# A change to a kernel

A Trainium2 kernel in raw Bass. Each change is traced through the code before it is run; then its result is given, and at the end why.

## The inputs

The reference program's inputs, by name, type and shape:

~~~text
x: float32 [1250, 512]
src: int32 [20000]
dst: int32 [20000]
edge_attr_4: float32 [20000, 4]
edge_attr_8: float32 [20000, 8]
edge_type_2: int32 [20000]
edge_weight: float32 [20000]
L0_gnn_W_up0: float32 [128, 128]
L0_gnn_W_up1: float32 [128, 128]
L0_gnn_W_mlp1: float32 [8, 64]
L0_gnn_W_mlp2: float32 [64, 64]
L0_gnn_W_mlp3: float32 [64, 64]
L0_gnn_W_mlp4: float32 [64, 512]
L0_gnn_W_out0: float32 [256, 128]
L0_gnn_W_out1: float32 [256, 128]
L1_gnn_W_gcn: float32 [512, 128]
L1_gnn_b_gcn: float32 [128]
L1_gnn_W_fc: float32 [512, 128]
L1_gnn_b_fc: float32 [512]
L2_gnn_W_self: float32 [512, 512]
L2_gnn_b_self: float32 [512]
L2_gnn_W_neigh: float32 [512, 512]
L2_gnn_b_neigh: float32 [512]
L3_gnn_basis1: float32 [30, 512, 512]
L3_gnn_att1: float32 [2, 30]
L3_gnn_gate_w1: float32 [2, 512, 1]
L3_gnn_root1: float32 [512, 512]
L3_gnn_bias1: float32 [512]
L3_gnn_basis2: float32 [30, 512, 512]
L3_gnn_att2: float32 [2, 30]
L3_gnn_gate_w2: float32 [2, 512, 1]
L3_gnn_root2: float32 [512, 512]
L3_gnn_bias2: float32 [512]
~~~

## The kernel

This version passes the check below. Parts that the changes do not touch are left out, as marked.

~~~python
import concourse.bass as bass
from concourse import mybir
from concourse.alu_op_type import AluOpType as ALU
from contextlib import ExitStack
import math
F32 = mybir.dt.float32
# ... lines 7 to 12 stand in the diff
MUL = 128
P = 125
NP = 128
NT = -(-NODES // NP)
NALL = NT * NP
TAIL = NODES - (NT - 1) * NP
ET = EDGES // P
EH = ET // 2
W = 32
WPAD = NODES + W
BODY = 8
TURNS = ET // BODY
HID, RB = 64, 8
FC = D // 128
BASES, REL = 30, 2
SILU_2MOM = 1.679177
SPANS = [(0, 512), (512, 1024), (1024, 1280)]
IC = 8
def gnn_program(nc, A, out):
    ctx = ExitStack()
    with ctx:
        def sem(name):
# ... lines 35 to 40 stand in the diff
            v = arena[0:rows, off:off + words]
            return v if dt == F32 else v.bitcast(dt)
        class Region:
            def __init__(self, lo, hi):
                self.at, self.hi = lo, hi
            def take(self, words, rows=128, dt=F32):
                off = self.at
                self.at += words + (words & 1)
                assert self.at <= self.hi, (self.at, self.hi)
                return at(off, words, rows, dt)
        SMALL = 2200
        AWORDS = NT * WPAD
        R1, R2 = SMALL, SMALL + AWORDS
        R3 = SMALL + 2 * AWORDS
        small = Region(0, SMALL)
        ident = small.take(128)
        onesM = small.take(128)
# ... lines 58 to 63 stand in the diff
        mv = small.take(NT * 2).rearrange("p (n s) -> p n s", n=NT)
        vare = small.take(NT)
        sd = small.take(NT)
        rs = small.take(NT)
        nt1 = small.take(NT)
        nt2 = small.take(NT)
        bgcn = small.take(1)
        brow = small.take(D, 1)
        brow2 = small.take(D, 1)
        AT = at(R1, AWORDS).rearrange("p (c n) -> p c n", c=NT)
        CNT = at(R2, AWORDS, 128, I16).rearrange("p (c n) -> p c n", c=NT)
        accT = at(R3, 8 * WPAD).rearrange("p (b n) -> p b n", b=8)
        edge = Region(R3 + 8 * WPAD, WORDS)
        rel = edge.take(ET, P)
        srcT = edge.take(ET, P)
        idx = edge.take(ET, 128, I32)
        yT = edge.take(4 * ET, P).rearrange("p (t m) -> p t m", m=4)
        valT = edge.take(5 * ET // 2, P, BF16).rearrange("p (t m) -> p t m", m=5)
        edge_mark = edge.at
        hD = nc.dram_tensor("h_scratch", (TURNS, 128, 4 * P), F32, kind="Internal").ap()
        upD = nc.dram_tensor("up_scratch", (NODES, D), F32, kind="Internal").ap()
        wD = nc.dram_tensor("w_scratch", (2, REL * 4, 128, D), F32, kind="Internal").ap()
        def transpose_nodes(tag, xs, xT, cols):
            t_pe, t_ev = sem(tag + "_tr"), sem(tag + "_ev")
            with nc.Block() as block:
                @block.tensor
                def _(pe):
                    for n in range(NT):
                        if n >= 2:
                            pe.wait_ge(t_ev, n - 1)
                        for c in range(FC):
                            last = pe.transpose(bank[n % 2][:, c * NP:(c + 1) * NP], cols(xs[:, n], c), ident)
                        last.then_inc(t_pe, 1)
                @block.vector
                def _(dve):
                    for n in range(NT):
                        dve.wait_ge(t_pe, n + 1)
                        dve.tensor_copy(xT[:, :, n * NP:(n + 1) * NP],
                                        bank[n % 2][:, 0:FC * NP].rearrange("p (c x) -> p c x", c=FC)).then_inc(t_ev, 1)
        def load_nodes(sp, xs, cleared, loaded):
            whole = (NT - 1) * NP
            sp.dma_start(xs[:, 0:NT - 1], A["x"][0:whole].rearrange("(n p) f -> p n f", p=NP)).then_inc(loaded, 16)
            sp.wait_ge(cleared, 1)
            sp.dma_start(xs[0:TAIL, NT - 1], A["x"][whole:NODES]).then_inc(loaded, 16)
        def plain_cols(x, c):
            return x[:, c * 128:(c + 1) * 128]
        def norm_nodes(tag, xs):
            d, a = sem(tag + "_d"), sem(tag + "_a")
            with nc.Block() as block:
                @block.vector
                def _(dve):
# ... lines 115 to 119 left out
                    for n in range(NT):
                        dve.bn_stats(stats[:, n], xs[:, n]).then_inc(d, 1)
# ... lines 122 to 134 left out
                    for n in range(NT):
                        dve.tensor_scalar(xs[:, n], xs[:, n], mv[:, n, 0:1], nt2[:, n:n + 1],
                                          ALU.subtract, ALU.mult).then_inc(d, 1)
                @block.scalar
                def _(act):
                    act.wait_ge(d, 2 * NT + 1)
                    act.activation(sd, vare, ACT.Sqrt).then_inc(a, 1)
        ph = Region(R1, R2)
# ... lines 143 to 159 left out
        ph = Region(R1 + CLEARED * WPAD, R2)
        stage = [ph.take(IC // 4 * D).rearrange("p (k o) -> p k o", o=D) for _ in range(2)]
        ph = Region(R2, R3)
# ... lines 163 to 169 left out
        ph = Region(R3, R3 + 8 * WPAD)
        FT = ph.take(ET * RB, P).rearrange("p (c s h j) -> p c s h j", s=4, h=2, j=RB)
# ... lines 172 to 178 left out
        ph = Region(edge_mark, WORDS)
        bas = [ph.take(IC * D, 4 * BASES) for _ in range(3)]
        e_ld = sem("e_ld"); e_cst = sem("e_cst"); e_dve = sem("e_dve"); e_tr = sem("e_tr")
        e_bc = sem("e_bc"); e_q = sem("e_q"); e_done = sem("e_done"); e_bcr = sem("e_bcr"); e_z = sem("e_z")
        m_ld = sem("m_ld"); m_z = sem("m_z"); m_t = sem("m_t"); m_f = sem("m_f"); m_mm = sem("m_mm"); m_h = sem("m_h")
        m_st = [sem(f"m_st{q}") for q in range(4)]
        b_ld = [sem(f"b_ld{k}") for k in range(3)]
        b_c = sem("b_c"); b_z = sem("b_z"); b_at = sem("b_at"); b_mm = sem("b_mm"); b_ev = sem("b_ev")
        b_st = [sem("b_st0"), sem("b_st1")]
        u_z = sem("u_z"); u_ld = sem("u_ld"); u_tr = sem("u_tr"); u_te = sem("u_te"); u_mm = sem("u_mm"); u_ev = sem("u_ev")
        u_st = [sem("u_st0"), sem("u_st1")]
# ... lines 190 to 195 left out
        NB = 128 // IC
# ... lines 197 to 202 left out
        with nc.Block() as block:
            @block.sync
            def _(sp):
                sp.dma_start(ident, A["ident"]).then_inc(e_ld, 16)
                for q, name in enumerate(("src", "dst", "edge_type_2")):
                    sp.dma_start(Li[:, q], A[name].rearrange("(b p x) -> p b x", b=2, p=EH)).then_inc(e_ld, 16)
                sp.dma_start(Lq[:, 3], A["edge_weight"].rearrange("(b p x) -> p b x", b=2, p=EH)).then_inc(e_ld, 16)
                sp.dma_start(Lf, A["edge_attr_8"].rearrange("(b p x) j -> p b (x j)", b=2, p=EH)).then_inc(e_ld, 16)
                sp.dma_start(La, A["edge_attr_4"].rearrange("(b p x) j -> p b (x j)", b=2, p=EH)).then_inc(e_ld, 16)
                sp.dma_start(mask, A["mask4"]).then_inc(b_c, 16)
                sp.dma_start(attp[:, 0:2], A["att1_rep"]).then_inc(b_c, 16)
                sp.dma_start(attp[:, 2:4], A["att2_rep"]).then_inc(b_c, 16)
                def store(u):
                    layer, c = u // NB, u % NB
# ... lines 217 to 220 left out
                for u in range(2 * NB):
                    if u >= 3:
                        sp.wait_ge(b_mm, (u - 2) * KB)
                    layer, c = u // NB, u % NB
                    v = A[f"L3_gnn_basis{layer + 1}"].rearrange("b (q i) o -> (b q) (i o)", q=4)
                    sp.dma_start(bas[u % 3], v[:, c * IC * D:(c + 1) * IC * D]).then_inc(b_ld[u % 3], 16)
# ... lines 227 to 233 left out
            def _(pool):
                pool.memset(onesM, 1.0).then_inc(e_cst, 1)
                pool.memset(onesr, 1.0).then_inc(e_cst, 1)
                pool.memset(zero, 0.0).then_inc(e_cst, 1)
                pool.memset(idx, 0).then_inc(e_cst, 1)
                pool.iota(iota32, pattern=[[1, W]], base=0, channel_multiplier=0,
                          allow_small_or_imprecise_dtypes=True).then_inc(e_cst, 1)
                for w in layer_w:
                    pool.memset(w, 0.0).then_inc(m_z, 1)
                pool.memset(attL, 0.0).then_inc(b_z, 1)
                pool.memset(xs0[:, NT - 1], 0.0).then_inc(u_z, 1)
                pool.wait_ge(m_z, 3)
                for half in range(2):
                    k, c = slice(half * RB, (half + 1) * RB), slice(half * HID, (half + 1) * HID)
                    pool.dma_start(W1b[k, c], A["L0_gnn_W_mlp1"]).then_inc(m_ld, 16)
                    pool.dma_start(W2b[c, c], A["L0_gnn_W_mlp2"]).then_inc(m_ld, 16)
                    pool.dma_start(W3b[c, c], A["L0_gnn_W_mlp3"]).then_inc(m_ld, 16)
                load_nodes(pool, xs0, u_z, u_ld)
                pool.dma_start(wup[:, 0], A["L0_gnn_W_up0"]).then_inc(u_ld, 16)
                pool.dma_start(wup[:, 1], A["L0_gnn_W_up1"]).then_inc(u_ld, 16)
                pool.wait_ge(e_done, 1)
                pool.memset(AT[:, 0:CLEARED], 0.0).then_inc(e_z, 1)
            @block.vector
            def _(dve):
# ... lines 258 to 275 left out
                for k in range(6):
# ... lines 277 to 279 left out
                    for s, (_, j, step) in enumerate(quantities[6 * g:6 * g + 6]):
                        src = bank[k][0:P, s * EH:(s + 1) * EH]
                        if step == RB:
                            dst = FT[:, b * TURNS // 2:(b + 1) * TURNS // 2, :, :, j].rearrange("p c s h -> p c h s")
                            src = src.rearrange("p (c h s) -> p c h s", h=2, s=4)
                        elif step == 4:
                            dst = yT[:, ts, j]
                        else:
                            dst = misc[:, j, ts]
# ... lines 289 to 426 left out
            def _(act):
                for g in range(GROUPS):
                    for layer in range(3):
                        for q in range(4):
# ... lines 431 to 433 left out
                            act.activation(layer_out[layer][:, q], bank[2 + q][:, 0:4 * P], ACT.Silu,
                                           scale=scales[layer]).then_inc(m_h, 1)
# ... lines 436 to 450 left out
        edge.at = edge_mark
# ... lines 452 to 460 left out
        ring = edge.take(BODY, 128, I32)
# ... lines 462 to 491 left out
        with nc.Block() as block:
            @block.sync
            def _(sp):
                for half in range(2):
                    sp.dma_start(W4[half * HID:(half + 1) * HID], A["L0_gnn_W_mlp4"]).then_inc(w4_ld, 16)
                def load(turn, j):
                    half = slice(j // 4 * HID, (j // 4 + 1) * HID)
                    src = hD[turn] if isinstance(turn, int) else hD[bass.ds(turn, 1)].rearrange("a p x -> (a p) x")
                    sp.dma_start(hS[half, j % 4], src[half, j % 4 * P:(j % 4 + 1) * P]).then_inc(h_ld[j], 16)
                for j in range(BODY):
                    load(0, j)
                with sp.Fori(0, TURNS - 1) as i:
                    for j in range(BODY):
                        sp.wait_ge(tpw_ready, i * BODY + j + 1)
                        load(i + 1, j)
            @block.scalar
            def _(act):
                act.activation(cnt_words[:, CSPLIT:], zero.to_broadcast([128, AWORDS - CSPLIT]), ACT.Copy).then_inc(z, 1)
                act.activation(at(R3, 8 * WPAD), zero.to_broadcast([128, 8 * WPAD]), ACT.Copy).then_inc(z, 1)
            @block.gpsimd
            def _(pool):
# ... lines 513 to 520 left out
                def onehots(p, t, ready, eqs, n):
# ... lines 522 to 527 left out
                    pool.tensor_tensor(Sy[p], e.unsqueeze(1).to_broadcast([P, 4, W]),
                                       y.unsqueeze(2).to_broadcast([P, 4, W]), ALU.mult).then_inc(ready, 1)
                    pool.tensor_tensor(Sw[p][:, 0:3 * W].rearrange("p (m w) -> p m w", m=3),
                                       e.unsqueeze(1).to_broadcast([P, 3, W]),
                                       v[:, 0:3].unsqueeze(2).to_broadcast([P, 3, W]), ALU.mult).then_inc(ready, 1)
                    pool.tensor_tensor(Sw[p][:, 3 * W:5 * W].rearrange("p (w r) -> p w r", r=2),
                                       e.unsqueeze(2).to_broadcast([P, W, 2]),
                                       v[:, 3:5].unsqueeze(1).to_broadcast([P, W, 2]), ALU.mult).then_inc(ready, 1)
                def turn(i, last, look):
                    for j in range(BODY):
# ... lines 538 to 544 left out
                        if not last:
                            pool.wait_ge(prod_done, t + 2)
                            pool.sem_inc(passed, 1)
                            pool.tensor_copy(ring[:, j:j + 1], idx[:, bass.ds(t + BODY, 1)]).then_inc(ring_done, 1)
                            pool.wait_ge(ring_done, t + 1)
                            pool.sem_inc(passed, 1)
# ... lines 551 to 556 left out
            def _(dve):
                dve.sem_inc(prod_done, 1)
                dve.sem_inc(acc_done, 2)
                dve.sem_inc(x_acc, 1)
                dve.memset(cnt_words[:, 0:CSPLIT], 0.0).then_inc(z, 1)
                dve.wait_ge(z, 6)
                def products(turn, j):
# ... lines 564 to 571 left out
                    dve.tensor_tensor(M[p][:, 2:8].rearrange("p (b m) u -> p b m u", b=2),
                                      tp[:, 2:4].unsqueeze(2).to_broadcast([P, 2, 3, MUL]),
                                      g[:, MUL:].rearrange("p (m u) -> p m u", m=3).unsqueeze(1).to_broadcast([P, 2, 3, MUL]),
                                      ALU.mult).then_inc(prod_done, 1)
# ... lines 576 to 587 left out
                def settle(i, j, look):
# ... lines 589 to 598 left out
                    if look:
                        with dve.If(further > 0):
                            with dve.Fori(0, further) as k:
                                dve.wait_ge(acc_done, t + 3)
                                dve.wait_ge(x_acc, seen + k + 1)
                                dve.tensor_tensor(relx[:, 0:1], rel[:, col], wsteps[:, bass.ds(k, 1)], ALU.add).then_inc(x_rel, 1)
# ... lines 605 to 621 left out
            def _(pe):
                pe.sem_inc(visit_done, 2)
# ... lines 624 to 665 left out
        xs = at(R3 + 8 * WPAD, NT * D).rearrange("p (n f) -> p n f", n=NT)
        ph = Region(R3 + 8 * WPAD + NT * D, WORDS)
        wout = ph.take(4 * 128).rearrange("p (q n) -> p q n", q=4)
        o_z = sem("o_z"); o_ld = sem("o_ld"); o_w = sem("o_w"); o_mm = sem("o_mm"); o_ev = sem("o_ev")
        with nc.Block() as block:
            @block.sync
            def _(sp):
                load_nodes(sp, xs, o_z, o_ld)
                sp.dma_start(wout[:, 0:2], A["L0_gnn_W_out0"].rearrange("(q p) n -> p q n", q=2)).then_inc(o_ld, 16)
                sp.dma_start(wout[:, 2:4], A["L0_gnn_W_out1"].rearrange("(q p) n -> p q n", q=2)).then_inc(o_ld, 16)
            @block.gpsimd
            def _(pool):
                pool.memset(xs[:, NT - 1], 0.0).then_inc(o_z, 1)
            @block.tensor
            def _(pe):
                pe.wait_ge(o_w, 1)
                for n in range(NT):
                    if n >= 2:
                        pe.wait_ge(o_ev, 2 * (n - 1))
                    ns = slice(n * NP, (n + 1) * NP)
                    for q in range(4):
                        first, second = (0, 7) if q == 0 else (q, 3 + q)
                        o = bank[n % 2][:, q * 128:(q + 1) * 128]
                        pe.matmul(o, accT[:, first, ns], wout[:, 0 if q == 0 else 2], start=True, stop=False)
                        last = pe.matmul(o, accT[:, second, ns], wout[:, 1 if q == 0 else 3], start=False, stop=True)
                    last.then_inc(o_mm, 1)
            @block.vector
            def _(dve):
                dve.wait_ge(o_ld, 64)
                dve.tensor_scalar(wout[:, 1], wout[:, 1], 1.0 / math.sqrt(3.0), None, ALU.mult).then_inc(o_w, 1)
                c = SILU_2MOM / math.sqrt(HID) / math.sqrt(2 * MUL) / 10.0
                for n in range(NT):
                    dve.wait_ge(o_mm, n + 1)
                    b = bank[n % 2][:, :]
                    dve.scalar_tensor_tensor(xs[:, n, 0:MUL], b[:, 0:MUL], c, xs[:, n, 0:MUL], ALU.mult, ALU.add).then_inc(o_ev, 1)
                    v = xs[:, n, MUL:].rearrange("p (u m) -> p m u", m=3)
                    dve.scalar_tensor_tensor(v, b[:, MUL:].rearrange("p (m u) -> p m u", m=3), c, v,
                                             ALU.mult, ALU.add).then_inc(o_ev, 1)
        norm_nodes("n0", xs)
        xT = at(R3, FC * NALL).rearrange("p (c n) -> p c n", c=FC)
        xnT = at(R3 + FC * NALL, FC * NALL).rearrange("p (c n) -> p c n", c=FC)
        transpose_nodes("t1", xs, xT, plain_cols)
        ph = Region(R3 + 8 * WPAD + NT * D, WORDS)
        wg = ph.take(FC * 128).rearrange("p (c n) -> p c n", c=FC)
        wf = ph.take(FC * 128).rearrange("p (c n) -> p c n", c=FC)
        wfT = ph.take(D)
        xw = ph.take(NT * 128).rearrange("p (n f) -> p n f", n=NT)
# ... lines 713 to 718 stand in the diff
                sp.dma_start(wg, A["L1_gnn_W_gcn"].rearrange("(c p) n -> p c n", c=FC)).then_inc(g_ld, 16)
                sp.dma_start(wf, A["L1_gnn_W_fc"].rearrange("(c p) n -> p c n", c=FC)).then_inc(g_ld, 16)
                sp.dma_start(bgcn, A["L1_gnn_b_gcn"].rearrange("(p a) -> p a", a=1)).then_inc(g_ld, 16)
                sp.dma_start(brow, A["L1_gnn_b_fc"].rearrange("(a n) -> a n", a=1)).then_inc(g_ld, 16)
            @block.tensor
            def _(pe):
                pe.wait_ge(g_ld, 64)
                for c in range(FC):
                    last = pe.transpose(bank[7][:, c * 128:(c + 1) * 128], wf[:, c], ident)
                last.then_inc(g_wt, 1)
                for n in range(NT):
                    if n >= 2:
                        pe.wait_ge(g_ev, n - 1)
                    for c in range(FC):
                        last = pe.matmul(bank[n % 2][:, 0:128], xT[:, c, n * NP:(n + 1) * NP], wg[:, c],
                                         start=(c == 0), stop=(c == FC - 1))
                    last.then_inc(g_mm, 1)
                for n in range(NT):
                    for s in range(NT):
                        last = pe.matmul(bank[6][:, n:n + 1], AT[:, s, n * NP:(n + 1) * NP], onesM[:, 0:1],
                                         start=(s == 0), stop=(s == NT - 1))
                last.then_inc(g_dg, 1)
                pe.wait_ge(g_ev, NT)
                for k, (lo, hi) in enumerate(SPANS):
                    for s in range(NT):
# ... lines 744 to 749 stand in the diff
                    if n >= 2:
                        pe.wait_ge(g_x, n - 1)
                    pe.matmul(bank[n % 2][:, :], hT[:, n * NP:(n + 1) * NP], wfT, start=True, stop=False)
                    pe.matmul(bank[n % 2][:, :], onesM[0:1, :], brow, start=False, stop=True).then_inc(g_o, 1)
            @block.scalar
            def _(act):
                act.wait_ge(g_wt, 1)
                act.activation(wfT, bank[7][:, :], ACT.Copy).then_inc(g_wt, 1)
                for k, (lo, hi) in enumerate(SPANS):
                    act.wait_ge(g_hm, k + 1)
                    act.activation(hT[:, lo:hi], bank[2 + k][:, 0:hi - lo], ACT.Identity, bias=bgcn).then_inc(g_he, 1)
            @block.vector
            def _(dve):
                for n in range(NT):
                    dve.wait_ge(g_mm, n + 1)
                    dve.tensor_copy(xw[:, n], bank[n % 2][:, 0:128]).then_inc(g_ev, 1)
                dve.wait_ge(g_dg, 1)
                dve.tensor_scalar(invdeg, bank[6][:, 0:NT], 1.0, None, ALU.max).then_inc(g_d2, 1)
                dve.wait_ge(g_d2, 1)
# ... lines 769 to 774 stand in the diff
        norm_nodes("n1", xs)
        transpose_nodes("t2", xs, xT, plain_cols)
        ph = Region(R3 + 8 * WPAD + NT * D, WORDS)
        raw = ph.take(FC * D).rearrange("p (c n) -> p c n", c=FC)
        wT = [ph.take(FC * D).rearrange("p (c n) -> p c n", c=FC) for _ in range(2)]
        s_ld = sem("s_ld"); s_tr = sem("s_tr"); s_te = sem("s_te"); s_nm = sem("s_nm"); s_ne = sem("s_ne")
        s_o = sem("s_o"); s_x = sem("s_x"); s_y = sem("s_y")
        with nc.Block() as block:
            @block.sync
            def _(sp):
                sp.dma_start(brow, A["L2_gnn_b_self"].rearrange("(a n) -> a n", a=1)).then_inc(s_ld, 16)
                sp.dma_start(brow2, A["L2_gnn_b_neigh"].rearrange("(a n) -> a n", a=1)).then_inc(s_ld, 16)
                sp.dma_start(raw, A["L2_gnn_W_neigh"].rearrange("(c p) n -> p c n", c=FC)).then_inc(s_ld, 16)
                sp.wait_ge(s_tr, FC)
                sp.dma_start(raw, A["L2_gnn_W_self"].rearrange("(c p) n -> p c n", c=FC)).then_inc(s_ld, 16)
            @block.tensor
            def _(pe):
# ... lines 792 to 811 left out
                for n in range(NT):
# ... lines 813 to 815 left out
                    for c in range(FC):
                        pe.matmul(a, xnT[:, c, n * NP:(n + 1) * NP], wT[0][:, c], start=(c == 0), stop=(c == FC - 1))
                    for c in range(FC):
                        pe.matmul(b, xT[:, c, n * NP:(n + 1) * NP], wT[1][:, c], start=(c == 0), stop=False)
                    pe.matmul(b, onesM[0:1, :], brow, start=False, stop=False)
                    pe.matmul(b, onesM[0:1, :], brow2, start=False, stop=True).then_inc(s_o, 1)
            @block.scalar
            def _(act):
                for k in range(2 * FC):
                    act.wait_ge(s_tr, k + 1)
                    act.activation(wT[k // FC][:, k % FC], bank[k % 2][:, :], ACT.Copy).then_inc(s_te, 1)
            @block.vector
            def _(dve):
                for g in range(FC * 3):
                    c, (lo, hi) = g // 3, SPANS[g % 3]
                    dve.wait_ge(s_nm, g + 1)
                    dve.tensor_copy(xnT[:, c, lo:hi], bank[4 + g % 4][:, 0:hi - lo]).then_inc(s_ne, 1)
                for n in range(NT):
                    dve.wait_ge(s_o, n + 1)
                    dve.scalar_tensor_tensor(xs[:, n], bank[n % 2][:, :], invdeg[:, n:n + 1], xs[:, n],
                                             ALU.mult, ALU.add).then_inc(s_x, 1)
# ... lines 837 to 966 stand in the diff
            @block.sync
            def _(sp):
                whole = (NT - 1) * NP
                sp.dma_start(out[0:whole].rearrange("(n p) f -> p n f", p=NP), x3[:, 0:NT - 1]).then_inc(f_st, 16)
                sp.dma_start(out[whole:NODES], x3[0:TAIL, NT - 1]).then_inc(f_st, 16)
                sp.wait_ge(f_st, 32)
_NAMES = ["x", "src", "dst", "edge_attr_4", "edge_attr_8", "edge_type_2", "edge_weight",
# ... lines 974 to 980 stand in the diff
    from concourse.bass_utils import run_bass_kernel_spmd
    nc = bacc.Bacc("TRN2", target_bir_lowering=False, num_devices=1)
    host = {name: np.ascontiguousarray(inputs[name]) for name in _NAMES}
# ... lines 984 to 989 stand in the diff
    aps = {}
    arrays = {}
    for name, a in host.items():
        arrays["in_" + name] = a
        aps[name] = nc.dram_tensor("in_" + name, a.shape, mybir.dt.from_np(a.dtype), kind="ExternalInput").ap()
    out = nc.dram_tensor("out_0", (NODES, D), F32, kind="ExternalOutput").ap()
    gnn_program(nc, aps, out)
    r = run_bass_kernel_spmd(nc, [arrays], core_ids=[0])
    return r.results[0]["out_0"]
~~~

## The check

Each version is built for the chip and then run in the instruction-level simulator with its race detector on. The run must end, and the outputs must be finite and agree with the reference within bounds. A version can fail by a data race, a semaphore race, a deadlock, NaN or inf, wrong values, a read of memory that it has not written, or a refusal by the build. The simulator fills memory that was never written with NaN and refuses most reads of bytes that still belong to an earlier tile. The race detector takes semaphore waits and drains, with what follows from them, as order. Queue order serves between TensorE's matmuls and transposes, except in the row-tile case below; on another engine it does not order a compute instruction's write after an earlier compute instruction's read, whatever the distance. It also counts as data races, when nothing orders them, two engines on one PSUM bank and 32-partition quadrant, reads included; two matmuls from different row tiles of one tiling mode into one bank and quadrant; and two Pool instructions in which different Q7 cores both read or both write the same 16 partitions, the cores being counted from each operand's start partition. A wait on an engine's compute instruction covers its earlier compute instructions. Most reads of SBUF or PSUM bytes last written under another tensor's name are refused, padding included.

## Change 1, to the kernel above

~~~diff
--- before.py
+++ after.py
@@ -7,6 +7,7 @@
 I32 = mybir.dt.int32
 I16 = mybir.dt.int16
 BF16 = mybir.dt.bfloat16
+F32R = mybir.dt.float32r
 ACT = mybir.ActivationFunctionType
 AX = mybir.AxisListType
 NODES, D, EDGES = 1250, 512, 20000
@@ -35,6 +36,7 @@
             return ctx.enter_context(nc.semaphore(name))
         WORDS = 53100
         arena = ctx.enter_context(nc.sbuf_tensor("arena", [128, WORDS], F32))
+        ARENA = nc.sbuf_base - 4 * WORDS
         bank = [ctx.enter_context(nc.psum_tensor(f"bank{k}", [128, 512], F32)) for k in range(8)]
         def at(off, words, rows=128, dt=F32):
             assert off + words <= WORDS, (off, words)
@@ -58,6 +60,9 @@
         iota32 = small.take(W, P)
         tab = small.take(3 * ET, 1, I32).rearrange("p (q t) -> p q t", q=3)
         turns_more = small.take(TURNS, 1, I32)
+        large = small.take(1, 1, I32)
+        cmax = small.take(1)
+        cmax1 = small.take(1, 1)
         invdeg = small.take(NT)
         zero = small.take(1)
         stats = small.take(NT * 6).rearrange("p (n s) -> p n s", n=NT)
@@ -713,6 +718,7 @@
         hT = ph.take(NALL)
         g_ld = sem("g_ld"); g_wt = sem("g_wt"); g_mm = sem("g_mm"); g_ev = sem("g_ev"); g_dg = sem("g_dg")
         g_hm = sem("g_hm"); g_he = sem("g_he"); g_o = sem("g_o"); g_x = sem("g_x"); g_d2 = sem("g_d2")
+        g_cm = sem("g_cm"); g_ct = sem("g_ct")
         with nc.Block() as block:
             @block.sync
             def _(sp):
@@ -744,6 +750,8 @@
                         last = pe.matmul(bank[2 + k][:, 0:hi - lo], xw[:, s], AT[:, s, lo:hi],
                                          start=(s == 0), stop=(s == NT - 1))
                     last.then_inc(g_hm, 1)
+                pe.wait_ge(g_cm, 1)
+                pe.transpose(bank[5][0:1, 0:128], cmax, ident).then_inc(g_ct, 1)
                 pe.wait_ge(g_he, 3)
                 pe.wait_ge(g_wt, 2)
                 for n in range(NT):
@@ -769,6 +777,11 @@
                 dve.reciprocal(nt1, invdeg).then_inc(g_d2, 1)
                 dve.wait_ge(g_d2, 2)
                 dve.tensor_copy(invdeg, nt1).then_inc(g_d2, 1)
+                dve.tensor_reduce(cmax, CNT.rearrange("p c n -> p (c n)"), AX.X, ALU.max).then_inc(g_cm, 1)
+                dve.wait_ge(g_ct, 1)
+                dve.tensor_reduce(cmax1, bank[5][0:1, 0:128], AX.X, ALU.max).then_inc(g_cm, 1)
+                dve.wait_ge(g_cm, 2)
+                dve.tensor_scalar(large, cmax1, 4096.0, None, ALU.is_gt).then_inc(g_cm, 1)
                 for n in range(NT):
                     dve.wait_ge(g_o, n + 1)
                     dve.tensor_tensor(xs[:, n], bank[n % 2][:, :], xs[:, n], ALU.add).then_inc(g_x, 1)
@@ -837,130 +850,215 @@
                     dve.wait_ge(s_x, n + 1)
                     dve.tensor_tensor(xs[:, n], xs[:, n], bank[2 + n % 2][:, :], ALU.add).then_inc(s_y, 1)
         norm_nodes("n2", xs)
-        x3 = at(R3, NT * D).rearrange("p (n f) -> p n f", n=NT)
-        R4 = R3 + NT * D
-        BT = [at(R1, NT * NALL).rearrange("p (c n) -> p c n", c=NT),
-              at(R4, NT * NALL).rearrange("p (c n) -> p c n", c=NT)]
-        R5 = R4 + NT * NALL
-        m_x3 = sem("m_x3")
+        R6 = R3 + FC * NALL
+        BT_AT = [R1, (WORDS - NT * NALL) // 8 * 8]
+        xTa = at(R3, FC * NALL).rearrange("p (c n) -> p c n", c=FC)
+        xTb = at(R2, FC * NALL).rearrange("p (c n) -> p c n", c=FC)
+        BTr = [nc.alloc_sbuf_tensor_at(f"counts_r{r}", [128, NT * NALL], F32R, offset=ARENA + 4 * BT_AT[r])[:, :]
+               .rearrange("p (c n) -> p c n", c=NT) for r in range(REL)]
+        BTw = [at(BT_AT[r], NT * NALL).rearrange("p (c n) -> p c n", c=NT) for r in range(REL)]
+        RINGS = 3
+        Z_AT = -(-(R2 + FC * NALL + 3 * FC * D) // 8) * 8
+        assert Z_AT + RINGS * 4 * 128 <= R3
+        Zr = nc.alloc_sbuf_tensor_at("z_parts", [128, RINGS * 4 * 128], F32R, offset=ARENA + 4 * Z_AT)[:, :] \
+            .rearrange("p (q r h f) -> p q r h f", q=RINGS, r=REL, h=2)
+        Zw = at(Z_AT, RINGS * 4 * 128).rearrange("p (q r h f) -> p q r h f", q=RINGS, r=REL, h=2)
+        ph = Region(R6, BT_AT[1])
+        cf = [ph.take(2 * NP).rearrange("p (n r) -> p n r", r=2) for _ in range(4)]
+        gw = [ph.take(FC * REL).rearrange("p (c r) -> p c r", c=FC) for _ in range(2)]
+        bT = [ph.take(FC) for _ in range(2)]
+        gate = ph.take(NT * REL).rearrange("p (n r) -> p n r", n=NT)
+        w_at = [ph.at, R2 + FC * NALL]
+        wrel = [at(w, 2 * FC * D).rearrange("p (r c n) -> p r c n", r=REL, c=FC) for w in w_at]
+        root = [at(w + 2 * FC * D, FC * D).rearrange("p (c n) -> p c n", c=FC) for w in w_at]
+        assert w_at[0] + 3 * FC * D <= BT_AT[1]
+        x3D = nc.dram_tensor("x3_scratch", (128, NT * D), F32, kind="Internal").ap()
+        xsflat = at(R3 + 8 * WPAD, NT * D)
+        x3 = at(R6, NT * D).rearrange("p (n f) -> p n f", n=NT)
+        x_sv = sem("x_sv"); x_bk = sem("x_bk")
+        w_ld = [sem("w_ld0"), sem("w_ld1")]
+        c_cv = sem("c_cv"); c_tr = sem("c_tr"); c_ev = [sem("c_ev0"), sem("c_ev1")]
+        t_tr = sem("t_tr"); t_te = sem("t_te")
+        def by_size(eng, program):
+            over = eng.value_load(large, min_val=0, max_val=1)
+            with eng.If(over > 0):
+                program(True)
+            with eng.Else():
+                program(False)
+        def load_layer(sp, layer):
+            sp.dma_start(gw[layer], A[f"gate_w{layer + 1}"]).then_inc(w_ld[layer], 16)
+            sp.dma_start(bT[layer], A[f"bias{layer + 1}_cols"]).then_inc(w_ld[layer], 16)
+            for r in range(REL):
+                sp.dma_start(wrel[layer][:, r], wD[layer, 4 * r:4 * r + 4].rearrange("q i o -> i q o")).then_inc(w_ld[layer], 16)
+            sp.dma_start(root[layer], A[f"L3_gnn_root{layer + 1}"].rearrange("(c p) n -> p c n", c=FC)).then_inc(w_ld[layer], 16)
         with nc.Block() as block:
-            @block.vector
-            def _(dve):
-                for n in range(NT):
-                    dve.tensor_copy(x3[:, n], xs[:, n]).then_inc(m_x3, 1)
-        ph = Region(R5, WORDS)
-        cf = [ph.take(2 * NP).rearrange("p (n r) -> p n r", r=2) for _ in range(4)]
-        c_cv = sem("c_cv"); c_tr = sem("c_tr"); c_ev = sem("c_ev")
-        with nc.Block() as block:
-            @block.scalar
-            def _(act):
+            @block.sync
+            def _(sp):
+                sp.dma_start(x3D, xsflat).then_inc(x_sv, 16)
+                sp.wait_ge(x_sv, 16)
+                sp.wait_ge(t_tr, NT)
+                load_layer(sp, 0)
+            @block.gpsimd
+            def _(pool):
                 for k in range(NT * NT):
                     s, d = k % NT, k // NT
-                    if k >= 4:
-                        act.wait_ge(c_tr, k - 3)
-                    act.activation(cf[k % 4], CNT[:, s, 2 * d * NP:2 * (d + 1) * NP].rearrange("p (n r) -> p n r", r=2),
-                                   ACT.Copy).then_inc(c_cv, 1)
+                    if k < 4:
+                        pool.wait_ge(t_tr, NT)
+                    else:
+                        pool.wait_ge(c_tr, k - 3)
+                    pool.tensor_copy(cf[k % 4], CNT[:, s, 2 * d * NP:2 * (d + 1) * NP]
+                                     .rearrange("p (n r) -> p n r", r=2)).then_inc(c_cv, 1)
             @block.tensor
             def _(pe):
+                for n in range(NT):
+                    if n >= 2:
+                        pe.wait_ge(t_te, n - 1)
+                    for c in range(FC):
+                        last = pe.transpose(bank[n % 2][:, c * NP:(c + 1) * NP], plain_cols(xs[:, n], c), ident)
+                    last.then_inc(t_tr, 1)
+                pe.wait_ge(t_te, NT)
                 for k in range(NT * NT):
                     pe.wait_ge(c_cv, k + 1)
                     if k >= 8:
-                        pe.wait_ge(c_ev, k - 7)
+                        pe.wait_ge(c_ev[k % 2], (k - 8) // 2 + 1)
                     for r in range(REL):
                         last = pe.transpose(bank[k % 8][:, r * NP:(r + 1) * NP], cf[k % 4][:, :, r], ident)
                     last.then_inc(c_tr, 1)
+            def counts(copy, eng, first, wide):
+                for k in range(first, NT * NT, 2):
+                    s, d = k % NT, k // NT
+                    eng.wait_ge(c_tr, k + 1)
+                    for r in range(REL):
+                        dst = (BTw if wide else BTr)[r][:, d, s * NP:(s + 1) * NP]
+                        last = copy(dst, bank[k % 8][:, r * NP:(r + 1) * NP])
+                    last.then_inc(c_ev[first], 1)
             @block.vector
             def _(dve):
-                for k in range(NT * NT):
-                    s, d = k % NT, k // NT
-                    dve.wait_ge(c_tr, k + 1)
-                    dve.tensor_copy(BT[0][:, d, s * NP:(s + 1) * NP], bank[k % 8][:, 0:NP])
-                    dve.tensor_copy(BT[1][:, d, s * NP:(s + 1) * NP], bank[k % 8][:, NP:2 * NP]).then_inc(c_ev, 1)
-        Z = [at(R2 + r * NT * D, NT * D).rearrange("p (n f) -> p n f", n=NT) for r in range(REL)]
-        ph = Region(R5, WORDS)
-        wr = ph.take(FC * D).rearrange("p (c n) -> p c n", c=FC)
-        gw = ph.take(FC * REL).rearrange("p (c r) -> p c r", c=FC)
-        gate = ph.take(NT * REL).rearrange("p (n r) -> p n r", n=NT)
-        r_lo = Region(R2 + REL * NT * D, R3)
-        wr2_ = r_lo.take(FC * D).rearrange("p (c n) -> p c n", c=FC)
-        xT3 = ph.take(FC * NALL).rearrange("p (c n) -> p c n", c=FC)
-        wbuf = [wr, wr2_]
-        x3D = nc.dram_tensor("x3_scratch", (128, NT * D), F32, kind="Internal").ap()
-        x_sv = sem("x_sv")
-        x3flat = at(R3, NT * D)
-        with nc.Block() as block:
-            @block.sync
-            def _(sp):
-                sp.dma_start(x3D, x3flat).then_inc(x_sv, 16)
-                sp.wait_ge(x_sv, 16)
+                for n in range(NT):
+                    dve.wait_ge(t_tr, n + 1)
+                    dve.tensor_copy(xTa[:, :, n * NP:(n + 1) * NP],
+                                    bank[n % 2][:, 0:FC * NP].rearrange("p (c x) -> p c x", c=FC)).then_inc(t_te, 1)
+                dve.wait_ge(x_sv, 16)
+                by_size(dve, lambda wide: counts(dve.tensor_copy, dve, 0, wide))
+            @block.scalar
+            def _(act):
+                act.wait_ge(x_sv, 16)
+                by_size(act, lambda wide: counts(lambda dst, src: act.activation(dst, src, ACT.Copy), act, 1, wide))
         for layer in range(2):
             tag = f"r{layer}"
-            transpose_nodes("t3" + tag, x3, xT3, plain_cols)
-            q_ld = [sem(tag + "_ld0"), sem(tag + "_ld1")]
-            q_c = sem(tag + "_c"); q_g = sem(tag + "_g"); q_gs = sem(tag + "_gs")
-            q_z = sem(tag + "_z"); q_ze = sem(tag + "_ze"); q_o = sem(tag + "_o"); q_e = sem(tag + "_e")
+            xin, xout = (xTa, xTb) if layer == 0 else (xTb, xTa)
+            g_mm = sem(tag + "_gates"); g_sg = sem(tag + "_sigmoid")
+            z_mm = sem(tag + "_z_ready"); z_hi = sem(tag + "_z_high"); z_lo = sem(tag + "_z_low")
+            z_us = sem(tag + "_z_used"); o_mm = sem(tag + "_sums_ready"); o_ev = sem(tag + "_sums_out")
+            ITEMS = FC * NT
             with nc.Block() as block:
                 @block.sync
                 def _(sp):
-                    sp.dma_start(gw, A[f"gate_w{layer + 1}"]).then_inc(q_c, 16)
-                    sp.dma_start(brow, A[f"L3_gnn_bias{layer + 1}"].rearrange("(a n) -> a n", a=1)).then_inc(q_c, 16)
-                    for r in range(REL):
-                        sp.dma_start(wbuf[r], wD[layer, 4 * r:4 * r + 4].rearrange("q i o -> i q o")).then_inc(q_ld[r], 16)
-                    if layer == 1:
-                        sp.dma_start(x3flat, x3D).then_inc(x_sv, 16)
-                    sp.wait_ge(q_z, NT)
-                    sp.dma_start(wbuf[0], A[f"L3_gnn_root{layer + 1}"].rearrange("(c p) n -> p c n", c=FC)).then_inc(q_ld[0], 16)
+                    if layer == 0:
+                        load_layer(sp, 1)
+                    else:
+                        sp.dma_start(at(R6, NT * D), x3D).then_inc(x_bk, 16)
                 @block.tensor
                 def _(pe):
-                    pe.wait_ge(q_c, 32)
+                    pe.wait_ge(w_ld[layer], 80)
                     for n in range(NT):
                         for c in range(FC):
-                            last = pe.matmul(bank[6][:, 2 * n:2 * n + 2], xT3[:, c, n * NP:(n + 1) * NP], gw[:, c],
+                            last = pe.matmul(bank[7][:, 2 * n:2 * n + 2], xin[:, c, n * NP:(n + 1) * NP], gw[layer][:, c],
                                              start=(c == 0), stop=(c == FC - 1))
-                    last.then_inc(q_g, 1)
-                    for k in range(REL * NT):
-                        r, n = k // NT, k % NT
-                        if n == 0:
-                            pe.wait_ge(q_ld[r], 16)
-                        if k >= 2:
-                            pe.wait_ge(q_ze, k - 1)
-                        for c in range(FC):
-                            last = pe.matmul(bank[k % 2][:, :], xT3[:, c, n * NP:(n + 1) * NP], wbuf[r][:, c],
-                                             start=(c == 0), stop=(c == FC - 1))
-                        last.then_inc(q_z, 1)
-                    pe.wait_ge(q_ld[0], 32)
-                    pe.wait_ge(q_ze, REL * NT)
-                    for n in range(NT):
-                        ns = slice(n * NP, (n + 1) * NP)
-                        o = bank[2 + n % 4][:, :]
-                        if n >= 4:
-                            pe.wait_ge(q_e, n - 3)
-                        pe.matmul(o, onesM[0:1, :], brow, start=True, stop=False)
-                        for c in range(FC):
-                            pe.matmul(o, xT3[:, c, ns], wbuf[0][:, c], start=False, stop=False)
-                        for k in range(REL * NT):
-                            r, d = k // NT, k % NT
-                            last = pe.matmul(o, BT[r][:, d, ns], Z[r][:, d], start=False, stop=(k == REL * NT - 1))
-                        last.then_inc(q_o, 1)
+                    last.then_inc(g_mm, 1)
+                    def transformed(i):
+                        c, n = i // NT, i % NT
+                        if i == 1:
+                            pe.wait_ge(g_sg, 1)
+                        if i >= 2:
+                            pe.wait_ge(z_lo, i - 1)
+                        for k in range(FC):
+                            last = pe.matmul(bank[6 + i % 2][:, 0:2 * 128], xin[:, k, n * NP:(n + 1) * NP],
+                                             wrel[layer][:, :, k, c * 128:(c + 1) * 128],
+                                             start=(k == 0), stop=(k == FC - 1))
+                        last.then_inc(z_mm, 1)
+                    def program(wide):
+                        transformed(0)
+                        for i in range(ITEMS):
+                            c, n = i // NT, i % NT
+                            if i + 1 < ITEMS:
+                                transformed(i + 1)
+                            sums = bank[3 * (c % 2):3 * (c % 2) + 3]
+                            if n == 0:
+                                if c >= 2:
+                                    pe.wait_ge(o_ev, 3 * (c - 1))
+                                for k in range(FC):
+                                    for o, (lo, hi) in zip(sums, SPANS):
+                                        pe.matmul(o[:, 0:hi - lo], root[layer][:, k, c * 128:(c + 1) * 128],
+                                                  xin[:, k, lo:hi], start=(k == 0), stop=False)
+                            pe.wait_ge(z_lo, i + 1)
+                            for r in range(REL):
+                                for h in range(1 if wide else 2):
+                                    z = (Zw if wide else Zr)[:, i % RINGS, r, h]
+                                    end = n == NT - 1 and r == REL - 1 and (wide or h == 1)
+                                    for o, (lo, hi) in zip(sums, SPANS):
+                                        last = pe.matmul(o[:, 0:hi - lo], z, (BTw if wide else BTr)[r][:, n, lo:hi],
+                                                         start=False, stop=end)
+                            last.then_inc(z_us, 1)
+                            if n == NT - 1:
+                                pe.wait_ge(z_us, i + 1)
+                                pe.sem_inc(o_mm, 1)
+                    by_size(pe, program)
                 @block.scalar
                 def _(act):
-                    act.wait_ge(q_g, 1)
-                    act.activation(gate.rearrange("p n r -> p (n r)"), bank[6][:, 0:REL * NT], ACT.Sigmoid).then_inc(q_gs, 1)
+                    act.wait_ge(w_ld[layer], 80)
+                    act.wait_ge(g_mm, 1)
+                    act.activation(gate.rearrange("p n r -> p (n r)"), bank[7][:, 0:REL * NT], ACT.Sigmoid).then_inc(g_sg, 1)
+                    act.wait_ge(g_sg, 1)
+                    def program(wide):
+                        for i in range(ITEMS + 1):
+                            if i < ITEMS:
+                                act.wait_ge(z_mm, i + 1)
+                                if i >= RINGS:
+                                    act.wait_ge(z_us, i - RINGS + 1)
+                                for r in range(REL):
+                                    act.activation((Zw if wide else Zr)[:, i % RINGS, r, 0],
+                                                   bank[6 + i % 2][:, r * 128:(r + 1) * 128], ACT.Copy,
+                                                   scale=gate[:, i % NT, r:r + 1]).then_inc(z_hi, 1)
+                            if i and i % NT == 0:
+                                c = i // NT - 1
+                                act.wait_ge(o_mm, c + 1)
+                                for o, (lo, hi) in zip(bank[3 * (c % 2):3 * (c % 2) + 3], SPANS):
+                                    act.activation(xout[:, c, lo:hi], o[:, 0:hi - lo],
+                                                   ACT.Relu if layer == 0 else ACT.Identity,
+                                                   bias=bT[layer][:, c:c + 1]).then_inc(o_ev, 1)
+                    by_size(act, program)
                 @block.vector
                 def _(dve):
-                    dve.wait_ge(q_gs, 1)
-                    for k in range(REL * NT):
-                        r, n = k // NT, k % NT
-                        dve.wait_ge(q_z, k + 1)
-                        dve.tensor_scalar(Z[r][:, n], bank[k % 2][:, :], gate[:, n, r:r + 1], None, ALU.mult).then_inc(q_ze, 1)
-                    for n in range(NT):
-                        dve.wait_ge(q_o, n + 1)
-                        o = bank[2 + n % 4][:, :]
-                        if layer == 0:
-                            dve.tensor_scalar(x3[:, n], o, 0.0, None, ALU.max).then_inc(q_e, 1)
-                        else:
-                            dve.wait_ge(x_sv, 32)
-                            dve.tensor_tensor(x3[:, n], o, x3[:, n], ALU.add).then_inc(q_e, 1)
+                    dve.wait_ge(g_sg, 1)
+                    def program(wide):
+                        for i in range(ITEMS):
+                            dve.wait_ge(z_hi, 2 * i + 2)
+                            if wide:
+                                dve.sem_inc(z_lo, 1)
+                                continue
+                            for r in range(REL):
+                                last = dve.scalar_tensor_tensor(Zr[:, i % RINGS, r, 1], bank[6 + i % 2][:, r * 128:(r + 1) * 128],
+                                                                gate[:, i % NT, r:r + 1], Zr[:, i % RINGS, r, 0].bitcast(F32),
+                                                                ALU.mult, ALU.subtract)
+                            last.then_inc(z_lo, 1)
+                    by_size(dve, program)
+        l_tr = sem("l_tr"); l_ad = sem("l_ad")
+        with nc.Block() as block:
+            @block.tensor
+            def _(pe):
+                for n in range(NT):
+                    if n >= 4:
+                        pe.wait_ge(l_ad, n - 3)
+                    for c in range(FC):
+                        last = pe.transpose(bank[n % 4][:, c * 128:(c + 1) * 128], xTa[:, c, n * NP:(n + 1) * NP], ident)
+                    last.then_inc(l_tr, 1)
+            @block.vector
+            def _(dve):
+                dve.wait_ge(x_bk, 16)
+                for n in range(NT):
+                    dve.wait_ge(l_tr, n + 1)
+                    dve.tensor_tensor(x3[:, n], bank[n % 4][:, :], x3[:, n], ALU.add).then_inc(l_ad, 1)
         norm_nodes("n3", x3)
         f_st = sem("f_st")
         with nc.Block() as block:
@@ -974,7 +1072,7 @@
           "L0_gnn_W_up0", "L0_gnn_W_up1", "L0_gnn_W_mlp1", "L0_gnn_W_mlp2", "L0_gnn_W_mlp3", "L0_gnn_W_mlp4",
           "L0_gnn_W_out0", "L0_gnn_W_out1", "L1_gnn_W_gcn", "L1_gnn_b_gcn", "L1_gnn_W_fc", "L1_gnn_b_fc",
           "L2_gnn_W_self", "L2_gnn_b_self", "L2_gnn_W_neigh", "L2_gnn_b_neigh",
-          "L3_gnn_basis1", "L3_gnn_root1", "L3_gnn_bias1", "L3_gnn_basis2", "L3_gnn_root2", "L3_gnn_bias2"]
+          "L3_gnn_basis1", "L3_gnn_root1", "L3_gnn_basis2", "L3_gnn_root2"]
 def kernel(**inputs):
     import numpy as np
     import concourse.bacc as bacc
@@ -984,6 +1082,7 @@
     for k in (1, 2):
         host[f"att{k}_rep"] = np.ascontiguousarray(np.repeat(np.asarray(inputs[f"L3_gnn_att{k}"]).T, 4, axis=0))
         gate = np.asarray(inputs[f"L3_gnn_gate_w{k}"]).reshape(REL, FC, 128)
+        host[f"bias{k}_cols"] = np.ascontiguousarray(np.asarray(inputs[f"L3_gnn_bias{k}"]).reshape(FC, 128).T)
         host[f"gate_w{k}"] = np.ascontiguousarray(gate.transpose(2, 1, 0))
     host["ident"] = np.eye(128, dtype=np.float32)
     host["mask4"] = np.tile(np.tile(np.eye(4, dtype=np.float32), (BASES, 1)), (1, REL))
~~~

### Trace

1. Hunks in order.
 - `F32R` dtype added.
 - `ARENA = nc.sbuf_base - 4 * WORDS`, the arena's byte address.
 - `large`, `cmax`, `cmax1` added to the small region.
 - `g_cm`, `g_ct` semaphores added. PE transposes `cmax` into bank 5, and DVE takes two maxima and sets `large`.
 - Relation stage rewritten. `BTr`/`BTw` lie at R1 and near the end of the arena, `Zr`/`Zw` below R3, and `cf`, `gw`, `bT`, `gate`, `wrel`, `root` from R6. `x3` is also at R6. `by_size` branches appear, with semaphores `x_sv`, `x_bk`, `w_ld`, `c_*`, `t_*`, `z_*`, `o_*`, `l_*`.
 - Input names changed: the bias now comes as `bias{k}_cols`.

2. Numbers. NT = 10, NALL = 1280, WPAD = 1282, AWORDS = 12820. R1 = 2200, R2 = 15020, R3 = 27840, R6 = 27840 + 5120 = 32960. `BT_AT[1]` = 40300 // 8 * 8 = 40296, ending at 53096 of 53100. `BT[0]` spans 2200 to 15000, below R2.

3. Small region. 256 (ident, onesM) + 32 + 480 + 20 + 10 + 2 + 60 + 20 + 50 + 2 + 1024 = 1956 words. The three new takes add 6, giving 1962 against 2200. It fits.

4. Size test. Does bank 5 collide with anything? The GCN block uses banks 0, 1, 2 to 4, 6 and 7, so bank 5 is free. DVE reduces CNT and raises `g_cm` to 1. PE waits for that and raises `g_ct`, DVE waits for that before reading bank 5, and then `dve.wait_ge(g_cm, 2)` precedes the write of `large`. PE reaches its wait after the `g_hm` matmuls. DVE owes nothing to `g_o` before that point, so no cycle exists. `large` is read only in later blocks.

5. First new block, xs at 38096 to 43216. `BT[1]` from 40296 overlaps xs. DVE and ACT both hold at `wait_ge(x_sv, 16)`, so the save has read xs. Each then waits on `c_tr`, which PE raises after all its xs transposes. `load_layer(sp, 0)` writes 34028 to 40172, also over xs, but stands after `x_sv` 16 and `t_tr` 10. Those two waits close it.

6. Count pipeline. At k = 0, Pool waits `t_tr` 10 and fills `cf[0]`. At k = 4 it waits `c_tr` 1, so `cf[0]` has been read. PE at k = 8 waits `c_ev[0]` >= 1, raised by DVE for k = 0. At k = 9 it waits `c_ev[1]` >= 1, raised by ACT. At k = 99 it waits `c_ev[1]` >= 46, which is item 91, the previous user of bank 3. Even banks go to DVE and odd to ACT, so the two never meet in one. PE enters with `t_te` 10, so banks 0 and 1 are free of the xT copies.

7. Names. In the narrow branch counts are written through `BTr` and read through `BTr`. In the wide branch both go through `BTw`. `Zr` is read by DVE with a bitcast of the same tensor. `large` gives every engine the same branch. How the builder treats `alloc_sbuf_tensor_at` over the arena is not something the Trainium skill says; no printed line shows a refusal.

8. Layer 0. `w_ld[0]` receives five DMAs, 80, and PE waits for 80. Gates land in bank 7; item 0 uses bank 6, and item 1 waits for `g_sg` before taking bank 7. Item i waits `z_lo` >= i - 1, which is item i - 2's second read of the same bank; DVE reads only after `z_hi` 2i + 2, so ACT and DVE do not share the bank. Ring of 3: ACT at i = 3 waits `z_us` >= 1, at i = 39 `z_us` >= 37, item 36, the same slot.

9. Could column sums deadlock? At i = 10 ACT first scales item 10, which PE transformed during i = 9, and then waits `o_mm` 1. PE raises that after its own `z_us` 10. At i = 20 PE waits `o_ev` 3, which ACT raises after the sums of column 0. No cycle appears. xTb is 15020 to 20140, the layer 1 weights 20140 to 26284, Z 26288 to 27824; all are disjoint. `load_layer(sp, 1)` touches `gw[1]` and `bT[1]`, which layer 0 does not use.

10. Layer 1's only new DMA: `sp.dma_start(at(R6, NT * D), x3D).then_inc(x_bk, 16)`. It writes 32960 to 38080. Is anything there still live? Region from R6: four `cf` of 256 words reach 33984. `gw[0]` is 33984 to 33992, `gw[1]` 33992 to 34000, `bT[0]` 34000 to 34004, `bT[1]` 34004 to 34008, `gate` 34008 to 34028. Every one lies inside the DMA's destination, on 128 partitions.

11. Who uses them in the same block? PE: `pe.matmul(bank[7][:, 2 * n:2 * n + 2], ..., gw[layer][:, c], ...)` reads `gw[1]`. ACT writes `gate` with the Sigmoid and reads it as `scale=gate[:, i % NT, r:r + 1]` for 40 items. DVE reads it in the narrow branch. ACT reads `bT[1]` as `bias=bT[layer][:, c:c + 1]`.

12. Does a wait order the DMA? SP issues it as the first instruction of its layer 1 program, with no wait before it. Nothing in the block waits on `x_bk`; the one wait is `dve.wait_ge(x_bk, 16)` in the next block. The block boundary orders only layer 0's work before it, and that does not cover layer 1's reads of `gw[1]`, `gate` and `bT[1]`. Their waits, `w_ld[1]` 80, `g_mm` and `g_sg`, say nothing of this DMA. The suspicion stands: a DMA write against PE and ACT reads and an ACT write, all unordered.

13. Also, the DMA that loaded `gw[1]` in layer 0 was awaited by PE and ACT only in layer 1. SP never waits `w_ld[1]`, so the two DMA writes to `gw[1]` and `bT[1]` on SP's queue are unordered too. The Trainium skill states that two DMAs through one engine or queue are not ordered, only a completion semaphore orders them.

14. Other overlap of this DMA: `wrel[0]` from 34028 is read only in layer 0, and xTa ends at 32960. Those are harmless. The last block reads xTa and adds into `x3` after both `x_bk` and `l_tr`, with banks reused after `l_ad`; sound.

15. Weighing. Everything up to layer 1 closes on printed waits. In layer 1 the restore of x3 lands on live gate weights, gates and biases with nothing ordering it, on every schedule. Wrong values would follow (gates and biases replaced by node features), but the race detector meets the unordered accesses first. The forecast is a data race.

Verdict before the run: it fails with a data race (chance of passing: 4 in 100).

### Result

The version failed with a data race.

~~~text
RaceCondition: Single-core race (core 0)
WRITE(arena) without proper synchronization with prior op WRITE(arena) that updates w_ld1 to 16, but this WRITE only waited on w_ld1 >= 0. Both are SDMA packets (numbered per (queue, engine) ring, over the whole run, in the order their producers registered them): prior is packets on HWDGE queue of SP (qSPDynamicHW) engines 0,1,2,3,4,5,6,7,8,9,10,11,12,13,14,15 (#350 on engine 0); current is packets on HWDGE queue of SP (qSPDynamicHW) engines 0,1,2,3,4,5,6,7,8,9,10,11,12,13,14,15 (#355 on engine 0): same ring (engine 0), but no packet from #350 up to (not including) #355 carries DMB or WB, and  [cut]
Prior Instruction I-12453 :  SP DMACopy out=[dt.float32@arena_set+33992:[[53100, 128], [1, 8]]] in=[dt.float32@in_gate_w2_set:[[8, 128], [1, 8]]] queue=qSPDynamicHW mode=Copy oob_is_err=True cce_op=AluOpType.bypass single_packet=False ant_dge_precooked=True  update:S[w_ld1]+=16
Current Instruction I-14427 :  SP DMACopy out=[dt.float32@arena_set+32960:[[53100, 128], [1, 5120]]] in=[dt.float32@x3_scratch_set:[[5120, 128], [1, 5120]]] queue=qSPDynamicHW mode=Copy oob_is_err=True cce_op=AluOpType.bypass single_packet=False ant_dge_precooked=True  update:S[x_bk]+=16
~~~

## Trying a fix

Step 13 found this pair: `w_ld1`'s prior write at 33992 (`gw[1]`, 8 words) and the `x_bk` restore at 32960 (5120 words). Steps 10 to 12 add the compute accesses. A destination outside 33984 to 34028 cures all and keeps the restore beside layer 1.

~~~diff
--- before.py
+++ after.py
@@ -875,5 +875,5 @@
         x3D = nc.dram_tensor("x3_scratch", (128, NT * D), F32, kind="Internal").ap()
         xsflat = at(R3 + 8 * WPAD, NT * D)
-        x3 = at(R6, NT * D).rearrange("p (n f) -> p n f", n=NT)
+        x3 = at(w_at[0], NT * D).rearrange("p (n f) -> p n f", n=NT)
         x_sv = sem("x_sv"); x_bk = sem("x_bk")
         w_ld = [sem("w_ld0"), sem("w_ld1")]
@@ -958,5 +958,5 @@
                         load_layer(sp, 1)
                     else:
-                        sp.dma_start(at(R6, NT * D), x3D).then_inc(x_bk, 16)
+                        sp.dma_start(at(w_at[0], NT * D), x3D).then_inc(x_bk, 16)
                 @block.tensor
                 def _(pe):
~~~

The restore now fills 34028 to 39148: above `gate`, below `BT_AT[1]` at 40296, inside the 6144 words of `wrel[0]` and `root[0]`. PE waited for their loads and read them in layer 0 only, so the block boundary orders both. `xs`, which shares 38096 onwards, is saved and transposed earlier. The last block still waits for `x_bk`. The remaining risk is a fault in layer 1's later items or the last block, which the stop hid. Chance of passing: 88 in 100.

The patched version passed the check.

The run confirms that moving the restore to 34028 to 39148 removes the race and that layer 1 and the last block pass the check too; the patched version was not run on a chip. The patch cures the fault, adds no wait, and keeps the restore beside layer 1. "A destination outside 33984 to 34028 cures all" is too wide: it must also miss every other live range, `xTa` for one.

## Why change 1 failed

The deciding rule is from the Trainium skill, page "DMA: Bandwidth & Descriptors": a queue does not order a DMA's write after an earlier DMA's write, and a wait for the earlier DMA's full completion count does.

Before the change, the restore went back to `x3`'s own words from R3, while `gw` and `gate` lay beyond R5, so the destination held no gate tile.

A chip would be harmed: even with the two DMAs in order, node features replace `bT[1]`, which ACT reads late as bias, and may replace `gw[1]` or `gate` before their last reads (not run).

The trace in hindsight. The forecast was right. Steps 10 to 12 decided it, by placing the live tiles inside the restore's destination and finding no wait before it; step 13 named the very pair reported. Step 1 is wrong in one detail: it puts all of `wrel` and `root` from R6, but layer 1's lie from 20140, as step 9 has it.

The race against layer 1's PE and ACT accesses, which the trace put first, comes from the same overlap. The message does not name it, and the patched version has neither. Step 7 left open how the builder treats `alloc_sbuf_tensor_at` over the arena; the failing run got past the build and the patched version keeps those tensors, which settles it for the check only.

To carry over. When a change sends a DMA into reused SBUF, add up the destination range and list every tile inside it that other work still reads or writes, or that an earlier DMA on any queue may still be loading. Neither SP's queue nor a block's end shows that a load issued by SP has landed; look for a wait on its semaphore that precedes the second DMA.
